# A change to a kernel

A Trainium2 kernel in raw Bass for eight cores. Each change is traced through the code before it is run; then its result is given, and at the end why.

## The kernel

This version passes the check below. Parts that the changes do not touch are left out, as marked.

~~~python
import numpy as np
from contextlib import ExitStack
import concourse.bass as bass
from concourse import mybir
# ... lines 5 to 10 stand in the diff
AX = mybir.AxisListType
P = 128
CORES = 8
B_ALL, S, D = 32, 64, 256
B = B_ALL // CORES
T = B * S
NT = T // P
T_KEYS = B_ALL * S
NT_KEYS = T_KEYS // P
KD = D // P
BPT = P // S
DEPTH = 2
LN_EPS = 1e-5
ROUND = 1.5 * 2.0 ** 23
class Stage:
    used = []
    def __init__(self, nc, name):
# ... lines 28 to 33 left out
    def sb(self, name, shape, dt=F32):
        return self.ctx.enter_context(self.nc.sbuf_tensor(f"{self.name}_{name}", shape, dt))
    def ps(self, name, shape, dt=F32):
        return self.ctx.enter_context(self.nc.psum_tensor(f"{self.name}_{name}", shape, dt))
    def sem(self, name):
        s = self.sem_ctx.enter_context(self.nc.semaphore(f"{self.name}_{name}"))
        self.sems.append(s)
        return s
# ... lines 42 to 51 left out
class Steps:
    def __init__(self, eng, sem, first=0):
        self.eng, self.sem, self.first, self.count = eng, sem, first, 0
    def __call__(self, ins):
        self.count += 1
        ins.then_inc(self.sem, 1)
        self.eng.wait_ge(self.sem, self.first + self.count)
def tile_cols(n, size=P):
    return slice(n * size, (n + 1) * size)
SMALL = (("ln_w", KD), ("ln_b", KD), ("s_in", 4 * KD), ("w_s", 4), ("smooth", 32), ("proj", 2), ("head_ln", 8), ("gates", 8), ("l1x_gain", 2 * KD))
def small_columns(name):
    names = [n for n, _ in SMALL]
    first = sum(width for _, width in SMALL[:names.index(name)])
    return slice(first, first + SMALL[names.index(name)][1])
# ... lines 66 to 73 left out
ROPE = 64
def rope_table():
    half = ROPE // 2
# ... lines 77 to 81 left out
def fp8_round(nc, link, y, yb, step, out):
    link(nc.vector.tensor_scalar(yb, y, FP8_MAX, -FP8_MAX, ALU.min, ALU.max))
    link(nc.vector.tensor_scalar(step.bitcast(U16), yb.bitcast(U16), 0x7F80, None, ALU.bitwise_and))
    link(nc.vector.tensor_scalar(step, step, 2.0 ** -6, ROUND * 2.0 ** -3, ALU.max, ALU.mult))
# ... lines 86 to 114 left out
def in_turn(steps, order, units):
    furthest, nearest = (f(ahead for _, ahead, *_ in order) for f in (max, min))
    for m in range(-furthest, units - nearest):
        for name, ahead, *part in order:
            if 0 <= m + ahead < units:
                steps[name](m + ahead, *part)
L0_TENSOR_ORDER = (("turn_normal", 1), ("project", 2, 1), ("turn_probs", 0), ("score", 1), ("mix", 0), ("out", -1), ("project", 3, 0))
L0_SCALAR_ORDER = (("turned", 1), ("copy_probs", 0), ("normals", 2, 0), ("exp", 1), ("normals", 2, 1), ("scale_out", 0))
L0_VECTOR_ORDER = (("count", 2, 0), ("quantise", -1), ("shifts", 2, 0), ("count", 2, 1), ("soft", 1), ("shifts", 2, 1), ("norm_probs", 1))
def l0_xattn(nc, a, env):
    HD = P
    NG, BLOCKS = a["l0_w"].shape[0], a["l0_w"].shape[3]
    HP = (BLOCKS - 4) // 2
    SCALE = float(1.0 / np.sqrt(HD))
    X, HT, CT, ident = env.X, env.HT, env.CT, env.ident
    NORMS = HP + 1
    UNITS = NG * NT
# ... lines 132 to 134 left out
    with ExitStack() as hold:
        sb = lambda name, shape, dt=F32: hold.enter_context(nc.sbuf_tensor(f"l0x_{name}", shape, dt))
# ... lines 137 to 147 left out
        with Stage(nc, "l0x") as st:
            first, second = RowNorm(st, "first"), RowNorm(st, "second")
# ... lines 150 to 159 left out
            stats, mv, var, rstd, shift = st.sb("stats", [P, 6, 6]), st.sb("mv", [P, 6, 2]), st.sb("var", [P, 6]), st.sb("rstd", [P, 6]), st.sb("shift", [P, 6])
# ... lines 161 to 163 left out
            top, total, tinv = (st.sb(s, [P, 2 * BPT]) for s in ("top", "total", "tinv"))
            y, cat = st.sb("y", [P, 2 * HP, P]), st.sb("cat", [P, DEPTH, 2 * HP, P])
            yb, pow2 = (st.sb(s, [P, 2 * HP, P], BF16) for s in ("yb", "pow2"))
            ps = st.ps("ps", [P, 8, 512])
            ps_ab = ps[:, 0:2, :].rearrange("p a (j c) -> p a j c", c=P)
            ps_n = ps[:, 2:4, :].rearrange("p b c -> p (b c)").rearrange("p (j c) -> p j c", c=P)
            ps_s = ps[:, 4, 0:2 * BPT * S].rearrange("p (a b t) -> p a b t", a=2, b=BPT)
            ps_p = ps[:, 5, 0:2 * P].rearrange("p (a c) -> p a c", a=2)
            ps_o = ps[:, 5:5 + BPT, 2 * P:2 * P + 2 * HP * S].rearrange("p b (c s) -> p b c s", s=S)
            ps_y = ps[:, 7, :].rearrange("p (n d) -> p n d", d=D)
            ps_h = ps[:, 7, :].rearrange("p (k n t) -> p k n t", k=KD, n=NT)
            names = ("ab_made", "counted", "aggregated", "prob_step", "var_made", "rstd_made", "shift_made", "normal_made", "n_turned", "qk_copied",
                     "scores_made", "soft_step", "exp_made", "probs_made", "p_turned", "p_copied", "o_made", "o_scaled", "y_step", "cat_made", "y_made", "added")
            sems = {s: st.sem(s) for s in names}
            g = lambda s: sems[s]
            of = lambda att: slice(att * NORMS, (att + 1) * NORMS)
            tile = lambda m: slice(m % NT * P, (m % NT + 1) * P)
            with st.block() as block:
                @block.sync
                def _(sp):
# ... lines 184 to 190 left out
                    sp.dma_start(CT[:, :, T:T_KEYS], ctxT[:, :, T:T_KEYS]).then_inc(rest_loaded, 16)
# ... lines 192 to 196 left out
                def _(pool):
# ... lines 198 to 206 left out
                    first.power(nc, env, pool)
                    second.power(nc, env, pool)
                    for m in range(UNITS):
# ... lines 210 to 213 left out
                def _(pe):
# ... lines 215 to 240 left out
                    def score(m):
                        pe.wait_ge(g("qk_copied"), m + 1)
                        pe.wait_ge(g("soft_step"), 2 * m)
                        for att in range(2):
                            for b in range(BPT):
                                ins = mm(ps_s[:, att, b, :], qT[:, att, b].rearrange("p h s -> p (h s)"), kT[:, att, b * S:(b + 1) * S], start=True, stop=True)
# ... lines 247 to 253 left out
                    def mix(m):
# ... lines 255 to 259 left out
                        ins.then_inc(g("o_made"), 1)
# ... lines 261 to 275 left out
                def _(act):
                    def normals(m, att):
                        act.wait_ge(g("shift_made"), 2 * m + att + 1)
# ... lines 279 to 283 left out
                        if att == 0 and m >= VALUES:
                            act.wait_ge(g("o_made"), m - VALUES + 1)
                        ins = nc.scalar.copy(value[:, m % VALUES, att, :], ps_ab[:, att, HP + 1, :])
                        ins.then_inc(g("normal_made"), 1)
                    def turned(m):
                        act.wait_ge(g("n_turned"), m + 1)
                        act.wait_ge(g("scores_made"), m)
                        for att in range(2):
                            w = ln[:, 2 * att, :]
                            nc.scalar.activation(qT[:, att], ps_n[:, 3 * att:3 * att + HP, :].rearrange("p h (b s) -> p b h s", b=BPT), ACT.Identity,
                                                 scale=w[:, 0:1], bias=w[:, 1:2])
# ... lines 295 to 297 left out
                    def exp(m):
                        act.wait_ge(g("soft_step"), 2 * m + 2)
                        nc.scalar.activation(scores[:], scores[:], ACT.Exp, scale=SCALE).then_inc(g("exp_made"), 1)
# ... lines 301 to 303 left out
                    def scale_out(m):
                        act.wait_ge(g("o_made"), m + 1)
                        act.wait_ge(g("cat_made"), m)
                        for c in range(2 * HP):
                            ins = nc.scalar.activation(y[:, c, :].rearrange("p (b s) -> p b s", s=S), ps_o[:, :, c, :], ACT.Copy,
                                                       scale=inv_smooth[:, c // HP, m // NT, c % HP:c % HP + 1])
# ... lines 310 to 320 left out
                    for k in range(KD):
                        nc.scalar.activation(HT[:, k, :], ps_h[:, k].rearrange("p n t -> p (n t)"), ACT.Identity,
                                             scale=ln_w[:, k:k + 1], bias=ln_b[:, k:k + 1]).then_inc(HT_made, 1)
                    act.wait_ge(HT_made, KD)
                    act.wait_ge(scales_made, 1)
                    def scale_in(j):
                        for k in range(KD):
                            nc.scalar.activation(x_in[:, j, k, :], HT[:, k, :], ACT.Copy, scale=inv[:, j, k:k + 1]).then_inc(x_scaled, 1)
                    scale_in(0)
                    for j in range(len(LIN)):
# ... lines 331 to 333 left out
                        for k in range(KD):
                            nc.scalar.activation(xs[:, j, k, :], x_in[:, j, k, :], ACT.Copy, scale=s_out[:, j, k:k + 1]).then_inc(xs_made, 1)
                    in_turn({"normals": normals, "turned": turned, "exp": exp, "copy_probs": copy_probs, "scale_out": scale_out}, L0_SCALAR_ORDER, UNITS)
                @block.vector
                def _(dve):
# ... lines 339 to 349 left out
                    def shifts(m, att):
# ... lines 351 to 353 left out
                        nc.vector.scalar_tensor_tensor(out=shift[:, of(att)], in0=mv[:, of(att), 0], scalar=-1.0, in1=rstd[:, of(att)],
                                                       op0=ALU.mult, op1=ALU.mult).then_inc(g("shift_made"), 1)
# ... lines 356 to 361 left out
                    def norm_probs(m):
                        dve.wait_ge(g("exp_made"), m + 1)
# ... lines 364 to 368 left out
                        tt(flat(probs[:]), flat(scores[:]), tinv[:].unsqueeze(2).to_broadcast([P, 2 * BPT, S]), ALU.mult).then_inc(g("probs_made"), 1)
                    def quantise(m):
                        dve.wait_ge(g("o_scaled"), m + 1)
                        link = Steps(dve, g("y_step"), FP8_LINKS * m)
                        fl = lambda v: v.rearrange("p c t -> p (c t)")
                        if m >= DEPTH:
                            dve.wait_ge(g("y_made"), m - DEPTH + 1)
                        fp8_round(nc, link, fl(y[:]), fl(yb[:]), fl(pow2[:]), fl(cat[:, m % DEPTH])).then_inc(g("cat_made"), 1)
# ... lines 377 to 379 left out
                    for n in range(NT):
                        first.apply(nc, dve, h[:, n, :], X, n).then_inc(h_made, 1)
# ... lines 382 to 391 left out
                    nc.vector.tensor_tensor(s_out[:], s_in.rearrange("p (j k) -> p j k", k=KD), w_s.unsqueeze(2).to_broadcast([P, len(LIN), KD]), ALU.mult).then_inc(scales_made, 1)
# ... lines 393 to 398 left out
                    dve.wait_ge(g("y_made"), UNITS)
# ... lines 400 to 423 left out
    link(nc.vector.scalar_tensor_tensor(out=x, in0=work, scalar=c, in1=x, op0=ALU.mult, op1=ALU.add))
    link(nc.vector.scalar_tensor_tensor(out=out, in0=work, scalar=-c, in1=x, op0=ALU.mult, op1=ALU.add))
# ... lines 426 to 435 left out
SUM_PIECES = 8
# ... lines 437 to 447 left out
class Ahead:
    def __init__(self, nc, a, env, sb):
        self.nc, self.a, self.env = nc, a, env
        self.w_v, self.w_k, self.k_bias, self.v_bias = sb("w_v", [P, KD, D]), sb("w_k", [P, KD, D]), sb("k_bias", [P, D]), sb("v_bias", [P, KD])
        self.stage = sb("stage", [P, 4, T_KEYS])
        self.rounded, self.mx = sb("rounded", [P, T_KEYS], BF16), sb("mx", [P, MX_WIDE], BF16)
# ... lines 454 to 459 left out
        self.sums, self.inv = sb("w_sums", [P, SUM_PIECES, 6]), sb("w_inv", [P, 6])
# ... lines 461 to 463 left out
        self.sem = {name: env.sem(f"ahead_{name}") for name in names}
    def banks(self, st):
        self.ps, self.ps_t = st.ps("ps_ahead", [P, DEPTH, V_CHUNK]), st.ps("ps_turn", [P, 8, P], BF16)
# ... lines 467 to 471 left out
    def load(self, sp):
        a, g, env = self.a, self.sem, self.env
        H = a["l1f_downT"].shape[0]
        for j, w in enumerate(("up", "gate")):
            sp.dma_start(env.l1f_up[:, :, j * H:(j + 1) * H], a[f"l1f_{w}T"].rearrange("(k p) h -> p k h", p=P)).then_inc(g["l1f_loaded"], 16)
# ... lines 477 to 488 left out
    def sync(self, sp, b):
# ... lines 490 to 493 left out
        for j, at in enumerate(L2F_LOADS_AT):
            if b == at:
                if j < 2:
                    sp.wait_ge(g["v_rounded"], 2 * (j + 1))
                else:
                    sp.wait_ge(g["whole"], 8)
# ... lines 500 to 533 left out
    TOTALS = ((0, 3), (3, 5), (5, 6))
    def total(self, pe, i):
        first, last = self.TOTALS[i]
        pe.wait_ge(self.sem["summed"], 2 * last)
# ... lines 538 to 566 left out
        for o, first in enumerate(ROUND_VALUES_AT):
# ... lines 568 to 571 left out
    def copy_values(self, act, ps, i):
        o, c = divmod(i, T_KEYS // V_CHUNK)
        act.wait_ge(self.sem["v_made"], i + 1)
        self.nc.scalar.activation(self.stage[:, o, c * V_CHUNK:(c + 1) * V_CHUNK], ps[:, i % DEPTH, :], ACT.Identity,
                                  bias=self.v_bias[:, o:o + 1]).then_inc(self.sem["v_copied"], 1)
    def half_values(self, o, half):
        return self.stage[:, o, half * MX_WIDE:(half + 1) * MX_WIDE]
    def shift_values(self, act, o, half):
# ... lines 580 to 583 left out
        self.nc.scalar.activation(v, v, ACT.Identity, scale=self.v_inv[:, o:o + 1], bias=self.shifts[:, 0:1]).then_inc(self.sem["v_shifted"], 1)
    def whole_values(self, act, o, half):
# ... lines 586 to 588 left out
        self.nc.scalar.activation(self.rounded[:, half * MX_WIDE:(half + 1) * MX_WIDE], self.half_values(o, half), ACT.Identity,
                                  bias=self.shifts[:, 1:2]).then_inc(self.sem["v_rounded"], 1)
    def ternary(self, i):
        env, j = self.env, i
        H = env.l1f_up.shape[2] // 2
# ... lines 594 to 599 left out
    def round_ternary(self, act, j, step, half):
# ... lines 601 to 604 left out
        if step == 0:
            act.wait_ge(g["scaled"], 1 + (j >= 3) + (j == 5))
            self.nc.scalar.activation(w, w, ACT.Copy, scale=self.inv[:, j:j + 1]).then_inc(g[f"ternary{j}"], 1)
        elif step == 1:
            act.wait_ge(g["cleared"], 3)
            act.wait_ge(g[f"ternary{j}"], half + 1)
            self.nc.scalar.activation(w, w, ACT.Identity, bias=self.shifts[:, 0:1]).then_inc(g[f"ternary{j}"], 1)
        else:
            act.wait_ge(g[f"ternary{j}"], half + 3)
            self.nc.scalar.activation(out, w, ACT.Sign, bias=self.shifts[:, 1:2]).then_inc(g["whole"], 1)
    def magnitude(self, act, j, step):
# ... lines 616 to 618 left out
        each, width = SUM_PIECES // w.shape[1], w.shape[1] * w.shape[2] // SUM_PIECES
        act.wait_ge(g["summed"], 2 * j + step)
# ... lines 621 to 623 left out
        ins.then_inc(g["summed"], 1)
    def copy(self, act, kind, i):
        env = self.env
# ... lines 627 to 640 left out
        for o, first in enumerate(ROUND_VALUES_AT):
# ... lines 642 to 651 left out
    def scale(self, dve, i):
        g, env = self.sem, self.env
        first, last = self.TOTALS[i]
# ... lines 655 to 658 left out
        add, floor = (1e-8, 0.0) if i == 0 else (0.0, 1e-5)
        link = Steps(dve, g["gamma_step"], 2 * i)
        link(self.nc.vector.tensor_scalar(gamma, self.ps[:, 1, 0:last - first], 1.0 / count, add, ALU.mult, ALU.add))
        link(self.nc.vector.tensor_scalar(gamma, gamma, floor, None, ALU.max))
        self.nc.vector.reciprocal(self.inv[:, first:last], gamma).then_inc(g["scaled"], 1)
    def round_values(self, dve, o, part):
        g, ts = self.sem, self.nc.vector.tensor_scalar
        s, i = self.env.v_scale[:, o:o + 1], self.v_inv[:, o:o + 1]
        link = Steps(dve, g["v_step"], 5 * o + min(part, 2))
        if part < 2:
            dve.wait_ge(g["v_copied"], (o + 1) * T_KEYS // V_CHUNK)
# ... lines 670 to 674 left out
        else:
            dve.wait_ge(g["v_shifted"], 2 * (o + 1))
            v = self.stage[:, o, :]
            ts(v, v, ROUND + 127.0, ROUND - 127.0, ALU.min, ALU.max).then_inc(g["v_clipped"], 1)
    K_LINKS = (3, 3, 3, 2)
    def round_keys(self, dve, u, part):
        g, nc = self.sem, self.nc
        tt, ts = nc.vector.tensor_tensor, nc.vector.tensor_scalar
        link = Steps(dve, g["k_step"], sum(self.K_LINKS) * u + sum(self.K_LINKS[:part]))
# ... lines 684 to 687 left out
        if part == 0:
# ... lines 689 to 691 left out
            tt(self.keys[:], self.ps[:, 0, :].rearrange("p (n d) -> p n d", d=D), self.k_bias[:].unsqueeze(1).to_broadcast([P, NT, D]), ALU.add).then_inc(g["k_read"], 1)
# ... lines 693 to 719 left out
        link = Steps(dve, g["mx_step"], sum(self.MX_LINKS) * i + sum(self.MX_LINKS[:part]))
# ... lines 721 to 738 left out
def l0_ffn(nc, a, env):
    E = a["l0f_gateT"].shape[1]
    TOTAL = a["l0f_down"].shape[0]
    ROUTED = TOTAL - a["L0_ffn_swd"].shape[0]
    TOP = 6
    GROUP = 2
# ... lines 745 to 749 left out
    PARTS, SLOT = 3, E
    rows = [min(P, TOTAL - b * P) for b in range(NB)]
    X, HT, ident, identb = env.X, env.HT, env.ident, env.identb
    with ExitStack() as hold:
        sb = lambda name, shape, dt=F32: hold.enter_context(nc.sbuf_tensor(f"l0f_{name}", shape, dt))
# ... lines 755 to 758 left out
        def load_weights(sp, i):
            first, last = i * GROUP * P, min((i + 1) * GROUP * P, TOTAL)
            sp.dma_start(up[:, i % RING, :, 0:last - first], a["l0f_up"][:, :, first:last]).then_inc(loaded[i % RING], 16)
            full = (last - first) // P
            if full:
                sp.dma_start(down[:, i % RING, 0:full, :], a["l0f_down"][first:first + full * P, :].rearrange("(r p) d -> p r d", p=P)).then_inc(loaded[i % RING], 16)
            if first + full * P < last:
                sp.dma_start(down[0:last - first - full * P, i % RING, full, :], a["l0f_down"][first + full * P:last, :]).then_inc(loaded[i % RING], 16)
# ... lines 767 to 769 left out
        with Stage(nc, "l0f_route") as st:
# ... lines 771 to 776 left out
            top, total, inv, more = (st.sb(s, [P, NT]) for s in ("top", "total", "inv", "more"))
# ... lines 778 to 780 left out
            gate_loaded, h_made, x_turned, x_copied, l_made, step, exp_made, found, one_made, parts_made, turned, copied = (st.sem(s) for s in names)
            wide = lambda v: v.unsqueeze(2).to_broadcast([P, NT, E])
            with st.block() as block:
# ... lines 784 to 818 left out
                def _(act):
# ... lines 820 to 826 left out
                    nc.scalar.activation(p[:], p[:], ACT.Exp).then_inc(exp_made, 1)
# ... lines 828 to 833 left out
                def _(dve):
# ... lines 835 to 841 left out
                    dve.wait_ge(exp_made, 1)
# ... lines 843 to 867 left out
            half, hid = (st.sb(s, [P, DEPTH, T]) for s in ("half", "hid"))
# ... lines 869 to 937 left out
def l1_xattn(nc, a, env):
    NH = 16
    HD = D // NH
# ... lines 941 to 943 left out
    X, ident, CT = env.X, env.ident, env.CT
    c_twice = env.c_twice = env.ctx.enter_context(nc.sbuf_tensor("c_twice", [P, KD, NT * BPT, 2, S], F32))
    with Stage(nc, "l1x") as st:
        wT = st.sb("wT", [P, 4, KD, D])
        row_norm = RowNorm(st, "norm")
        bias = st.sb("bias", [P, 4, D])
# ... lines 950 to 959 left out
        top, total, inv = (st.sb(s, [P, NT, NH]) for s in ("top", "total", "inv"))
        probsT, o, oT, y = st.sb("probsT", [P, NT, NH // 2, P]), st.sb("o", [P, NT, D]), st.sb("oT", [P, NT, KD, P]), st.sb("y", [P, NT, D])
        ps_first, ps_t, ps_o = st.ps("ps_first", [P, 2, 512]), st.ps("ps_t", [P, 2 * KD, P]), st.ps("ps_o", [P, NT, D])
        ps_s, ps_second = st.ps("ps_s", [P, NH, S]), st.ps("ps_second", [P, 2, 512])
# ... lines 964 to 974 left out
        Q, K, V, O = range(4)
        with st.block() as block:
            @block.sync
            def _(sp):
                for j, w, loaded in ((K, "k_img", "k_loaded"), (Q, "q", "q_loaded"), (V, "v_img", "v_loaded")):
                    sp.dma_start(wT[:, j], a[f"l1x_{w}T"].rearrange("(k p) o -> p k o", p=P)).then_inc(g(loaded), 16)
                for j, w in ((Q, "q"), (K, "k_img"), (V, "v_img"), (O, "o")):
                    sp.dma_start(bias[:, j, :], a[f"L1_xattn_{w}_b"].partition_broadcast(P)).then_inc(g("bias_loaded"), 16)
                sp.dma_start(wT[:, O], a["l1x_oT"].rearrange("(k p) o -> p k o", p=P)).then_inc(g("o_loaded"), 16)
            @block.gpsimd
            def _(pool):
# ... lines 986 to 991 left out
                nc.gpsimd.affine_select(out=head_mask[:], in_=head_mask[:], compare_op=ALU.is_ge, fill=0.0, base=0,
                                        pattern=[[-HD, HH]], channel_multiplier=1).then_inc(g("masked"), 1)
                pool.wait_ge(g("masked"), 3)
                nc.gpsimd.affine_select(out=head_mask[:], in_=head_mask[:], compare_op=ALU.is_ge, fill=0.0, base=HD - 1,
                                        pattern=[[HD, HH]], channel_multiplier=-1).then_inc(g("masked"), 1)
                row_norm.power(nc, env, pool)
                for k in range(KD):
                    nc.gpsimd.tensor_copy(c_twice[:, k], CT[:, k, 0:NT * P].rearrange("p (b s) -> p b s", s=S).unsqueeze(2).to_broadcast([P, NT * BPT, 2, S])).then_inc(g("c_copied"), 1)
# ... lines 1000 to 1003 left out
            def _(pe):
# ... lines 1005 to 1037 left out
                def mix(n):
# ... lines 1039 to 1046 left out
                    ins.then_inc(g("o_made"), 1)
# ... lines 1048 to 1091 left out
            def _(act):
# ... lines 1093 to 1098 left out
                def exp(n):
                    act.wait_ge(g("soft_step"), 2 * n + 2)
                    nc.scalar.activation(scores[:, n], scores[:, n], ACT.Exp, scale=float(SCALE)).then_inc(g("exp_made"), 1)
# ... lines 1102 to 1104 left out
                def copy_mix(n):
                    act.wait_ge(g("o_made"), n + 1)
                    nc.scalar.copy(o[:, n, :], ps_o[:, n, :]).then_inc(g("o_copied"), 1)
# ... lines 1108 to 1125 left out
            def _(dve):
# ... lines 1127 to 1135 left out
                def spread_values(n):
                    dve.wait_ge(g("v_made"), n + 1)
                    tt(values[:, n], ps_v[n], bias[:, 2:3, :].to_broadcast([P, BPT, D]), ALU.add).then_inc(g("value_step"), 1)
# ... lines 1139 to 1143 left out
                def scale(n):
# ... lines 1145 to 1160 left out
                def norm_probs(n):
                    link = Steps(dve, g("norm_step"), 2 * n)
                    dve.wait_ge(g("exp_made"), n + 1)
# ... lines 1164 to 1166 left out
                def add(n):
                    dve.wait_ge(g("y_made"), n + 1)
                    tt(y[:, n, :], ps_y[n], bias[:, 3, :], ALU.add).then_inc(g("y_read"), 1)
# ... lines 1170 to 1200 left out
def l2_ffn(nc, a, env):
    H = a["l2f_outT"].shape[0]
    HK = H // P
    X, identb = env.X, env.identb
    upT, downT, gamma = env.l2f_up, env.l2f_down, env.l2f_gamma
    with Stage(nc, "l2f") as st:
# ... lines 1207 to 1212 left out
        bias = st.sb("bias", [P, 2 * H])
# ... lines 1214 to 1227 left out
        with st.block() as block:
# ... lines 1229 to 1232 left out
            def _(sp):
                sp.dma_start(bias[:, 0:H], a["L2_ffn_gate_b"].partition_broadcast(P)).then_inc(bias_loaded, 16)
                sp.dma_start(bias[:, H:2 * H], a["L2_ffn_val_b"].partition_broadcast(P)).then_inc(bias_loaded, 16)
                sp.dma_start(out_bias[:], a["L2_ffn_out_b"].partition_broadcast(P)).then_inc(bias_loaded, 16)
            @block.vector
            def _(dve):
                row_norm.count(nc, dve, X)
                def round_x(n, p):
                    link = Steps(dve, x_step, n * X_LINKS)
# ... lines 1242 to 1245 left out
                def round_inter(n, p):
                    link = Steps(dve, i_step, n * I_LINKS)
                    link(nc.vector.tensor_scalar(scales[:, n, 0:2], gamma[:, 0:2], x_stat[:, p, 1:2], None, ALU.mult))
                    dve.wait_ge(gate_summed, n + 1)
                    nc.vector.scalar_tensor_tensor(out=gate[:], in0=ps_gate[:], scalar=scales[:, n, 0:1], in1=bias[:, 0:H],
                                                   op0=ALU.mult, op1=ALU.add).then_inc(gate_made, 1)
                    dve.wait_ge(val_summed, n + 1)
                    nc.vector.scalar_tensor_tensor(out=val[:], in0=ps_val[:], scalar=scales[:, n, 1:2], in1=bias[:, H:2 * H],
# ... lines 1254 to 1334 left out
class LowRank:
    LOADS = 7
    def __init__(self, nc, a, env):
        self.nc, self.a = nc, a
        self.ctx = env.ctx.enter_context(ExitStack())
        sb = lambda name, shape, dt=F32: self.ctx.enter_context(nc.sbuf_tensor(f"l3x_{name}", shape, dt))
        self.QC, self.KVC, self.HD, self.NH = a["L3_xattn_W_dq"].shape[1], a["L3_xattn_W_kvc"].shape[1], 128, a["l3x_uq"].shape[1]
# ... lines 1342 to 1345 left out
        raw = lambda name, width: self.ctx.enter_context(nc.sbuf_tensor(f"l3x_{name}", [self.HD, self.NH, width], F32))
# ... lines 1347 to 1370 left out
    def copy(self, act, ps, heads):
        for h in heads:
            slot, half = h % self.PLACES, slice(h % 2 * self.KVC, (h % 2 + 1) * self.KVC)
# ... lines 1374 to 1378 left out
def l1_ffn(nc, a, env):
    H = a["l1f_downT"].shape[0]
    HK = H // P
    X, ident = env.X, env.ident
    upT, downT, gamma = env.l1f_up, env.l1f_down, env.l1f_gamma
    low = env.low_rank = LowRank(nc, a, env)
    with Stage(nc, "l1f") as st:
# ... lines 1386 to 1394 left out
        with st.block() as block:
# ... lines 1396 to 1402 left out
            def _(pe):
# ... lines 1404 to 1414 left out
                for b in range(HK):
                    for first, ps, read, done in ((0, ps_up, silu_made, up_made), (H, ps_gate, hidden_made, gate_made)):
                        if b >= DEPTH:
                            pe.wait_ge(read, b - DEPTH + 1)
                        for k in range(KD):
                            ins = nc.tensor.matmul(ps[:, b % DEPTH, 0:T], upT[:, k, first + b * P:first + (b + 1) * P], xT[:, k, :], start=(k == 0), stop=(k == KD - 1))
# ... lines 1421 to 1425 left out
            def _(act):
                act.wait_ge(x_turned, 1)
                nc.scalar.copy(xT[:].rearrange("p k (n t) -> p n k t", t=P), ps_x[:]).then_inc(x_copied, 1)
                for b in range(HK):
# ... lines 1430 to 1432 left out
                    nc.scalar.activation(act_up[:, b % DEPTH, :], ps_up[:, b % DEPTH, 0:T], ACT.Silu, scale=gamma[:, 0:1]).then_inc(silu_made, 1)
            @block.vector
            def _(dve):
                row_norm.count(nc, dve, X)
                for n in range(NT):
                    row_norm.apply(nc, dve, xh[:, n, :], X, n).then_inc(xh_made, 1)
                nc.vector.tensor_tensor(out_scale[:], gamma[:, 2:3], env.gates[:, 5:6], ALU.mult).then_inc(scale_made, 1)
                for b in range(HK):
                    dve.wait_ge(silu_made, b + 1)
                    dve.wait_ge(gate_made, b + 1)
                    if b >= DEPTH:
                        dve.wait_ge(down_made, b - DEPTH + 1)
                    nc.vector.scalar_tensor_tensor(out=hidden[:, b % DEPTH, :], in0=ps_gate[:, b % DEPTH, 0:T], scalar=gamma[:, 1:2], in1=act_up[:, b % DEPTH, :],
                                                   op0=ALU.mult, op1=ALU.mult).then_inc(hidden_made, 1)
                dve.wait_ge(scale_made, 1)
                dve.wait_ge(down_made, HK)
# ... lines 1449 to 1455 stand in the diff
    for m in range(units):
        at = m * (T_KEYS // L2_BANK) % L2_BANKS
        long_first = at == L2_BANKS - 2
        widths = (2, 1, 1) if long_first else (1, 2, 1)
        firsts = (0, 2, 3) if long_first else (2, 0, 3)
        for k, (width, first) in enumerate(zip(widths, firsts)):
            banks = [(at + b) % L2_BANKS for b in range(width)]
            assert banks == list(range(banks[0], banks[0] + width))
            all_pieces.append((first * L2_BANK, width * L2_BANK, banks[0], max(last[b] for b in banks)))
            for b in banks:
                last[b] = L2_PIECES * m + k + 1
            at += width
    return all_pieces
def l2_xattn(nc, a, env):
    NH, HD, PARTS = L2_HEADS, L2_HEAD, L2_PARTS
    ROWS = PARTS * HD
    QSCALE = float(1.0 / np.sqrt(HD))
    X, ident, identb = env.X, env.ident, env.identb
    with ExitStack() as hold:
        sb = lambda name, shape, dt=F32: hold.enter_context(nc.sbuf_tensor(f"l2x_{name}", shape, dt))
        PAIR, BASE = 2, L2_BASE
        NB2 = NH // PAIR
        QT, KT, V, v_scale = sb("QT", [P, NB2, T], BF16), env.KT, env.V, env.v_scale
        q_scale, minus_q_scale = sb("q_scale", [P, NT, NH]), sb("minus_q_scale", [P, NT, NH])
        w_p = sb("w_p", [P, KD, D])
        p_bias = sb("p_bias", [P, D])
        with Stage(nc, "l2x_queries") as st:
            norm = RowNorm(st, "norm")
            w_q, bias = st.sb("w_q", [P, KD, D]), st.sb("bias", [P, D])
            xh, xT = st.sb("xh", [P, NT, D]), st.sb("xT", [P, KD, T])
            qk, scale, inv = st.sb("qk", [P, NT, D]), st.sb("scale", [P, NT, NH]), st.sb("inv", [P, NT, NH])
            parts_wide = st.sb("parts", [P, NT, NH, BASE], BF16)
            parts = parts_wide[:, :, :, 0:ROWS].rearrange("p n h (a d) -> p (n h) a d", d=HD)
# ... lines 1489 to 1494 left out
            with st.block() as block:
                @block.sync
                def _(sp):
                    sp.dma_start(w_q[:], a["L2_xattn_Wq"].rearrange("(k p) o -> p k o", p=P)).then_inc(loaded, 16)
                    sp.dma_start(bias[:], a["L2_xattn_bq"].partition_broadcast(P)).then_inc(loaded, 16)
# ... lines 1500 to 1537 left out
                def _(dve):
                    tt, ts = nc.vector.tensor_tensor, nc.vector.tensor_scalar
                    link = Steps(dve, step)
                    heads = qk[:].rearrange("p n (h d) -> p (n h) d", d=HD)
                    flat = lambda v: v[:].rearrange("p n h -> p (n h)")
                    wide = lambda v: flat(v).unsqueeze(2).to_broadcast([P, NT * NH, HD])
# ... lines 1544 to 1547 left out
                    link(tt(qk[:], ps_q[:], bias[:].unsqueeze(1).to_broadcast([P, NT, D]), ALU.add))
                    link(ts(qk[:], qk[:], QSCALE, None, ALU.mult))
                    link(nc.vector.tensor_reduce(flat(scale), heads, AX.X, ALU.max, apply_absolute_value=True))
                    link(ts(scale[:], scale[:], 1.0 / 127.0, LEAST, ALU.mult, ALU.max))
                    link(nc.vector.reciprocal(inv[:], scale[:]))
                    link(tt(heads, heads, wide(inv), ALU.mult))
                    link(ts(qk[:], qk[:], ROUND, -ROUND, ALU.add, ALU.add))
                    link(ts(qk[:], qk[:], 127.0, -127.0, ALU.min, ALU.max))
                    link(nc.vector.tensor_copy(q_scale[:], scale[:]))
                    link(ts(minus_q_scale[:], scale[:], -1.0, None, ALU.mult))
                    dve.wait_ge(cleared, 1)
                    for part in range(PARTS):
                        link(nc.vector.tensor_copy(parts[:, :, part, :], heads))
                    dve.sem_inc(parts_made, 1)
        out = sb("out", [P, NT, D])
        with Stage(nc, "l2x") as st:
            WIDE, TURNS_OUT = T_KEYS // 2, L2_LAG + 1
            HT8 = NT_KEYS // 2
# ... lines 1566 to 1577 stand in the diff
            read_by = lambda m, j: L2_PIECES * (m + 1) if j else L2_PIECES * m + (1 if pieces[L2_PIECES * m][1] == WIDE else 2)
            larger_found = st.sem("larger_found")
            with st.block() as block:
                @block.sync
                def _(sp):
                    for m in range(UNITS):
                        p = m % TURNS_OUT
# ... lines 1585 to 1603 stand in the diff
                        h, n = divmod(m, NT)
                        rows = slice(h % PAIR * BASE, (h % PAIR + 1) * BASE)
                        first, width, bank, free_after = pieces[L2_PIECES * m + k]
                        if free_after > 0:
                            pe.wait_ge(exp_made, free_after)
                        for c in range(0, width, L2_BANK):
                            ins = nc.tensor.matmul(bank_of(bank, width)[:, c:c + L2_BANK], QT[rows, h // PAIR, n * P:(n + 1) * P],
                                                   KT[rows, h // PAIR, first + c:first + c + L2_BANK], start=True, stop=True)
                        ins.then_inc(s_made, 1)
                    def mix(m):
# ... lines 1614 to 1639 stand in the diff
                def _(dve):
                    def find(m, k):
# ... lines 1642 to 1668 stand in the diff
            turned, scaled, y_made, y_read, added = (st.sem(s) for s in ("turned", "scaled", "y_made", "y_read", "added"))
            with st.block() as block:
                @block.tensor
                def _(pe):
                    for k in range(KD):
                        for n in range(NT):
                            ins = nc.tensor.transpose(ps_t[:, k, n * P:(n + 1) * P], out[:, n, k * P:(k + 1) * P], ident[:])
                    ins.then_inc(turned, 1)
                    pe.wait_ge(scaled, KD)
                    for n in range(NT):
                        for k in range(KD):
                            ins = nc.tensor.matmul(ps_y[:, n, :], oT[:, k, n * P:(n + 1) * P], w_p[:, k, :], start=(k == 0), stop=(k == KD - 1))
                    ins.then_inc(y_made, 1)
                @block.scalar
                def _(act):
                    act.wait_ge(turned, 1)
                    for k in range(KD):
                        nc.scalar.activation(oT[:, k, :], ps_t[:, k, :], ACT.Copy, scale=v_scale[:, k:k + 1]).then_inc(scaled, 1)
                @block.vector
                def _(dve):
                    dve.wait_ge(y_made, 1)
                    nc.vector.tensor_tensor(y[:], ps_y[:], p_bias[:].unsqueeze(1).to_broadcast([P, NT, D]), ALU.add).then_inc(y_read, 1)
                    dve.wait_ge(y_read, 1)
                    nc.vector.scalar_tensor_tensor(out=X[:], in0=y[:], scalar=env.gates[:, 2:3], in1=X[:], op0=ALU.mult, op1=ALU.add).then_inc(added, 1)
def l3_xattn(nc, a, env):
    low = env.low_rank
    QC, KVC, HD, NH, LR, HALF, q_up, v_out = low.QC, low.KVC, low.HD, low.NH, low.LR, ROPE // 2, low.q_up, low.v_out
    LOOKBACK = 8
    SCALE = float(1.0 / np.sqrt(HD + ROPE).astype(np.float32))
    BIG = 1e30
    X, ident, CT = env.X, env.ident, env.CT
    with Stage(nc, "l3x") as st:
# ... lines 1701 to 1717 left out
        top, total, inv = (st.sb(s, [P, NT, NH]) for s in ("top", "total", "inv"))
        probsT, oT = st.sb("probsT", [P, NT, NH // 2, P]), st.sb("oT", [P, NT, NH // 2, P])
        ps = st.ps("ps", [P, 8, 512])
        two_banks = lambda bank, width: ps[:, bank:bank + 2, :].rearrange("p b c -> p (b c)").rearrange("p (h c) -> p h c", c=width)
        q_bank = lambda n, half: 2 if n > 0 or half > 0 else 0
        ps_s, ps_T = two_banks(0, S), two_banks(4, P)
# ... lines 1724 to 1728 left out
        names = ("indexed", "masked", "converted", "xh_made", "x_turned", "x_copied", "low_made", "low_copied",
                 "key_step", "key_made", "key_turned", "keys_copied", "values_made", "values_spread", "q_made", "rope_step",
                 "q_copied", "q_roped", "q_turned", "qT_copied", "mask_step", "masks_made", "scores_made", "s_read", "soft_step", "norm_step", "exp_made",
                 "probs_made", "p_turned", "p_copied", "o_made", "o_copied", "y_made", "added")
        sems = {s: st.sem(s) for s in names}
        g = lambda s: sems[s]
        wide_heads = lambda v, heads=NH: v.unsqueeze(1).to_broadcast([P, heads, v.shape[1]])
        wide_keys = lambda v: v.unsqueeze(2).to_broadcast([P, NH, S])
        heads_of = lambda half: slice(half * NH // 2, (half + 1) * NH // 2)
        with st.block() as block:
# ... lines 1739 to 1749 left out
            def _(pe):
                mm = nc.tensor.matmul
                def project_queries(n, half):
# ... lines 1753 to 1755 left out
                    bank, width = q_bank(n, half), NH // 2 * LR
                    for c in range(2):
                        ins = mm(ps[:, bank + c, :], qcT[:, tile_cols(n)], q_up[:].rearrange("c h r -> c (h r)")[:, half * width + c * 512:half * width + (c + 1) * 512],
# ... lines 1759 to 1768 left out
                def score(n):
                    if n > 0:
                        pe.wait_ge(g("s_read"), n)
                    for half in range(2):
                        pe.wait_ge(g("qT_copied"), 2 * n + half + 1)
                        for h in range(half * NH // 2, (half + 1) * NH // 2):
                            for b in range(BPT):
                                ins = mm(ps_s[b * S:(b + 1) * S, h, :], qT[:, n, h, b * S:(b + 1) * S], keysT[:, n * P + b * S:n * P + (b + 1) * S], start=True, stop=True)
# ... lines 1777 to 1786 left out
                def mix(n):
                    pe.wait_ge(g("p_copied"), n + 1)
                    for bank in range(2):
                        pairs_of = slice(bank * NH // 4, (bank + 1) * NH // 4)
# ... lines 1791 to 1793 left out
                        ins.then_inc(g("o_made"), 1)
# ... lines 1795 to 1844 left out
            def _(act):
# ... lines 1846 to 1851 left out
                def exp(n):
                    act.wait_ge(g("soft_step"), 3 * n + 3)
                    nc.scalar.activation(scores[n], scores[n], ACT.Exp).then_inc(g("exp_made"), 1)
# ... lines 1855 to 1857 left out
                def copy_mix(n):
                    for bank in range(2):
                        act.wait_ge(g("o_made"), 2 * n + bank + 1)
                        pairs_of = slice(bank * NH // 4, (bank + 1) * NH // 4)
# ... lines 1862 to 1884 left out
            def _(dve):
# ... lines 1886 to 1895 left out
                link = Steps(dve, g("mask_step"))
# ... lines 1897 to 1936 left out
                def soft(n):
# ... lines 1938 to 1940 left out
                    tt(scores[n], ps_s, wide_heads(scaled_good[:, n, :]), ALU.mult).then_inc(g("s_read"), 1)
# ... lines 1942 to 1945 left out
                def norm_probs(n):
                    dve.wait_ge(g("exp_made"), n + 1)
# ... lines 1948 to 1968 left out
def l3_ffn(nc, a, env):
    H = a["L3_ffn_w_gate"].shape[0]
    HK = H // P
    X, identb = env.X, env.identb
# ... lines 1973 to 2075 left out
class Env:
    def __init__(self, nc, a, ctx):
        sb = lambda name, shape, dt=F32: ctx.enter_context(nc.sbuf_tensor(name, shape, dt))
        self.sem = lambda name: ctx.enter_context(nc.semaphore(name))
        self.stored = self.sem("stored")
        self.X = sb("X", [P, NT, D])
# ... lines 2082 to 2092 left out
        sb = lambda name, shape, dt=F32: self.ctx.enter_context(nc.sbuf_tensor(name, shape, dt))
# ... lines 2094 to 2102 left out
        self.V, self.v_scale = sb("V", [P, NT_KEYS, D], BF16), sb("v_scale", [P, KD])
# ... lines 2104 to 2109 left out
        env = Env(nc, a, ctx)
# ... lines 2111 to 2165 left out
~~~

## The check

Each version is built for the chip and then run in the instruction-level simulator with its race detector on. The run must end, and the outputs must be finite and agree with the reference within bounds. A version can fail by a data race, a semaphore race, a deadlock, NaN or inf, wrong values, a read of memory that it has not written, or a refusal by the build. The simulator fills memory that was never written with NaN and refuses most reads of bytes that still belong to an earlier tile.

## Change 1, to the kernel above

~~~diff
--- before.py
+++ after.py
@@ -5,6 +5,7 @@
 F32 = mybir.dt.float32
 BF16 = mybir.dt.bfloat16
 I32 = mybir.dt.int32
+I16 = mybir.dt.int16
 U16 = mybir.dt.uint16
 ALU = mybir.AluOpType
 ACT = mybir.ActivationFunctionType
@@ -1449,7 +1450,8 @@
                 nc.vector.scalar_tensor_tensor(out=X[:], in0=ps_y[:, :, 0:D], scalar=out_scale[:], in1=X[:], op0=ALU.mult, op1=ALU.add).then_inc(added, 1)
 L2_LAG = 2
 L2_TENSOR_ORDER = (("score", 1, 2), ("score", 2, 0), ("score", 2, 1), ("mix", -L2_LAG))
-L2_VECTOR_ORDER = (("find", 1, 2), ("quantise", 0, 0), ("quantise", 0, 1), ("find", 2, 0), ("find", 2, 1), ("finish", -L2_LAG))
+L2_VECTOR_ORDER = (("find", 1, 2), ("largest", 1), ("widen", 0, 0), ("widen", 0, 1), ("find", 2, 0), ("find", 2, 1), ("finish", -L2_LAG))
+L2_GROUP, L2_WHOLE_DEPTH = 4, 3
 L2_BANKS, L2_BANK, L2_PIECES = 7, 512, 3
 def score_pieces(units):
     last, all_pieces = [0] * L2_BANKS, []
@@ -1566,12 +1568,13 @@
             UNITS = NH * NT
             pieces = score_pieces(UNITS)
             LN255 = float(np.log(255.0))
-            e, r, rT = env.l1f_up, st.sb("r", [P, TURNS_OUT, T_KEYS], BF16), st.sb("rT", [P, TURNS_OUT, NT_KEYS, P], BF16)
+            whole = env.l1f_up[:].rearrange("p a b -> p (a b)").bitcast(I16).rearrange("p (d t) -> p d t", t=T_KEYS)
+            r, rT = st.sb("r", [P, TURNS_OUT, T_KEYS], BF16), st.sb("rT", [P, TURNS_OUT, NT_KEYS, P], BF16)
             top, larger, shift = st.sb("top", [P, DEPTH, L2_PIECES]), st.sb("larger", [P, DEPTH]), st.sb("shift", [P, DEPTH])
-            sums, total = st.sb("sums", [P, DEPTH, NT, L2_PIECES]), st.sb("total", [P, NT])
-            ps_s, ps_o = st.ps("ps_s", [P, L2_BANKS * L2_BANK]), st.ps("ps_o", [P, NT, 2 * HD])
-            names = ("s_made", "topped", "shift_made", "exp_made", "rounded", "o_made", "summed", "out_made")
-            s_made, topped, shift_made, exp_made, rounded, o_made, summed, out_made = (st.sem(s) for s in names)
+            sums, total, ln255 = st.sb("sums", [P, DEPTH, NT, L2_GROUP, L2_PIECES]), st.sb("total", [P, NT, L2_GROUP]), st.sb("ln255", [P, 1])
+            ps_s, ps_o = st.ps("ps_s", [P, L2_BANKS * L2_BANK]), st.ps("ps_o", [P, NT, L2_GROUP * HD])
+            names = ("constant_made", "s_made", "topped", "shift_made", "exp_made", "widened", "o_made", "summed", "out_made")
+            constant_made, s_made, topped, shift_made, exp_made, widened, o_made, summed, out_made = (st.sem(s) for s in names)
             turned = [[st.sem(f"turned{p}{j}") for j in range(2)] for p in range(TURNS_OUT)]
             half = lambda j: slice(j * WIDE, (j + 1) * WIDE)
             bank_of = lambda bank, width: ps_s[:, bank * L2_BANK:bank * L2_BANK + width]
@@ -1585,19 +1588,11 @@
                         if m >= TURNS_OUT:
                             sp.wait_ge(o_made, m - TURNS_OUT + 1)
                         for j in range(2):
-                            sp.wait_ge(rounded, 2 * m + j + 1)
+                            sp.wait_ge(widened, 2 * m + j + 1)
                             sp.dma_start_transpose(rT[:, p, j * HT8:(j + 1) * HT8, :], r[:, p, half(j)]).then_inc(turned[p][j], 16)
                 @block.gpsimd
                 def _(pool):
-                    for m in range(UNITS):
-                        h, n = divmod(m, NT)
-                        p = slice(m % DEPTH, m % DEPTH + 1)
-                        pool.wait_ge(topped, L2_PIECES * (m + 1))
-                        nc.gpsimd.tensor_scalar(larger[:, p], top[:, m % DEPTH, 0:1], top[:, m % DEPTH, 1:2], top[:, m % DEPTH, 2:3], ALU.max, ALU.max).then_inc(larger_found, 1)
-                        if m >= DEPTH:
-                            pool.wait_ge(exp_made, L2_PIECES * (m - DEPTH + 1))
-                        pool.wait_ge(larger_found, m + 1)
-                        nc.gpsimd.tensor_scalar(shift[:, p], larger[:, p], minus_q_scale[:, n, h:h + 1], LN255, ALU.mult, ALU.add).then_inc(shift_made, 1)
+                    nc.gpsimd.memset(ln255[:], LN255).then_inc(constant_made, 1)
                 @block.tensor
                 def _(pe):
                     def score(m, k):
@@ -1614,26 +1609,37 @@
                         h, n = divmod(m, NT)
                         for j in range(2):
                             pe.wait_ge(turned[m % TURNS_OUT][j], 16 * (m // TURNS_OUT + 1))
-                        if n == 0:
-                            pe.wait_ge(out_made, h)
+                        group, of_group = divmod(h, L2_GROUP)
+                        if n == 0 and of_group == 0:
+                            pe.wait_ge(out_made, group)
                         for t in range(NT_KEYS):
-                            ins = nc.tensor.matmul(ps_o[:, n, 0:HD], rT[:, m % TURNS_OUT, t, :], V[:, t, h * HD:(h + 1) * HD], start=(t == 0), stop=(t == NT_KEYS - 1))
+                            ins = nc.tensor.matmul(ps_o[:, n, of_group * HD:(of_group + 1) * HD], rT[:, m % TURNS_OUT, t, :], V[:, t, h * HD:(h + 1) * HD], start=(t == 0), stop=(t == NT_KEYS - 1))
                         ins.then_inc(o_made, 1)
                     in_turn({"score": score, "mix": mix}, L2_TENSOR_ORDER, UNITS)
                 @block.scalar
                 def _(act):
                     def exp(m, k):
                         h, n = divmod(m, NT)
+                        group, of_group = divmod(h, L2_GROUP)
                         first, width, bank, _ = pieces[L2_PIECES * m + k]
                         if k == 0:
-                            if m >= DEPTH:
-                                act.wait_ge(rounded, 2 * (m - DEPTH + 1))
+                            if m >= L2_WHOLE_DEPTH:
+                                act.wait_ge(widened, 2 * (m - L2_WHOLE_DEPTH + 1))
                             act.wait_ge(shift_made, m + 1)
-                            if n == 0 and h >= DEPTH:
-                                act.wait_ge(summed, 3 * (h - DEPTH + 1))
-                        nc.scalar.activation(e[:, m % DEPTH, first:first + width], bank_of(bank, width), ACT.Exp, scale=q_scale[:, n, h:h + 1],
-                                             bias=shift[:, m % DEPTH:m % DEPTH + 1], accum_out=sums[:, h % DEPTH, n, k:k + 1]).then_inc(exp_made, 1)
+                            if n == 0 and of_group == 0 and group >= DEPTH:
+                                act.wait_ge(summed, 3 * (group - DEPTH + 1))
+                        nc.scalar.activation(whole[:, m % L2_WHOLE_DEPTH, first:first + width], bank_of(bank, width), ACT.Exp, scale=q_scale[:, n, h:h + 1],
+                                             bias=shift[:, m % DEPTH:m % DEPTH + 1], accum_out=sums[:, group % DEPTH, n, of_group, k:k + 1]).then_inc(exp_made, 1)
+                    def move(m):
+                        h, n = divmod(m, NT)
+                        p = slice(m % DEPTH, m % DEPTH + 1)
+                        if m >= DEPTH:
+                            act.wait_ge(exp_made, L2_PIECES * (m - DEPTH + 1))
+                        act.wait_ge(larger_found, m + 1)
+                        nc.scalar.activation(shift[:, p], larger[:, p], ACT.Identity, scale=minus_q_scale[:, n, h:h + 1], bias=ln255[:, 0:1]).then_inc(shift_made, 1)
+                    act.wait_ge(constant_made, 1)
                     for m in range(UNITS):
+                        move(m)
                         for k in range(L2_PIECES):
                             exp(m, k)
                 @block.vector
@@ -1642,27 +1648,35 @@
                         _, width, bank, _ = pieces[L2_PIECES * m + k]
                         dve.wait_ge(s_made, L2_PIECES * m + k + 1)
                         if m >= DEPTH and k == 0:
+                            dve.wait_ge(larger_found, m - DEPTH + 1)
+                        nc.vector.tensor_reduce(top[:, m % DEPTH, k:k + 1], bank_of(bank, width), AX.X, ALU.max).then_inc(topped, 1)
+                    def largest(m):
+                        p = slice(m % DEPTH, m % DEPTH + 1)
+                        dve.wait_ge(topped, L2_PIECES * (m + 1))
+                        if m >= DEPTH:
                             dve.wait_ge(shift_made, m - DEPTH + 1)
-                        nc.vector.tensor_reduce(top[:, m % DEPTH, k:k + 1], bank_of(bank, width), AX.X, ALU.max).then_inc(topped, 1)
-                    def quantise(m, j):
+                        nc.vector.tensor_reduce(larger[:, p], top[:, m % DEPTH, :], AX.X, ALU.max).then_inc(larger_found, 1)
+                    def widen(m, j):
                         dve.wait_ge(exp_made, read_by(m, j))
                         if m >= TURNS_OUT:
                             dve.wait_ge(turned[m % TURNS_OUT][j], 16 * (m // TURNS_OUT))
-                        nc.vector.tensor_scalar(r[:, m % TURNS_OUT, half(j)], e[:, m % DEPTH, half(j)], ROUND, -ROUND, ALU.add, ALU.add).then_inc(rounded, 1)
+                        nc.vector.tensor_copy(r[:, m % TURNS_OUT, half(j)], whole[:, m % L2_WHOLE_DEPTH, half(j)]).then_inc(widened, 1)
                     def finish(m):
-                        h, n = divmod(m, NT)
-                        if n < NT - 1:
+                        group, of_group = divmod(m, NT * L2_GROUP)
+                        if of_group < NT * L2_GROUP - 1:
                             return
-                        link = Steps(dve, summed, 3 * h)
-                        if h > 0:
-                            dve.wait_ge(out_made, h)
-                        link(nc.vector.tensor_reduce(total[:], sums[:, h % DEPTH], AX.X, ALU.add))
+                        link = Steps(dve, summed, 3 * group)
+                        if group > 0:
+                            dve.wait_ge(out_made, group)
+                        link(nc.vector.tensor_reduce(total[:], sums[:, group % DEPTH], AX.X, ALU.add))
                         link(nc.vector.reciprocal(total[:], total[:]))
                         link(nc.vector.tensor_scalar(total[:], total[:], LEAST, None, ALU.max))
-                        dve.wait_ge(o_made, (h + 1) * NT)
-                        nc.vector.tensor_tensor(out[:, :, h * HD:(h + 1) * HD], ps_o[:, :, 0:HD], total[:].unsqueeze(2).to_broadcast([P, NT, HD]),
-                                                ALU.mult).then_inc(out_made, 1)
-                    in_turn({"find": find, "quantise": quantise, "finish": finish}, L2_VECTOR_ORDER, UNITS)
+                        dve.wait_ge(o_made, m + 1)
+                        cols = slice(group * L2_GROUP * HD, (group + 1) * L2_GROUP * HD)
+                        by_head = lambda v: v.rearrange("p n (h d) -> p n h d", d=HD)
+                        nc.vector.tensor_tensor(by_head(out[:, :, cols]), by_head(ps_o[:]),
+                                                total[:].unsqueeze(3).to_broadcast([P, NT, L2_GROUP, HD]), ALU.mult).then_inc(out_made, 1)
+                    in_turn({"find": find, "largest": largest, "widen": widen, "finish": finish}, L2_VECTOR_ORDER, UNITS)
         with Stage(nc, "l2x_out") as st:
             oT, y = st.sb("oT", [P, KD, T]), st.sb("y", [P, NT, D])
             ps_t, ps_y = st.ps("ps_t", [P, KD, T]), st.ps("ps_y", [P, NT, D])
~~~

### Trace

1. The hunks in order.
 - Imports: adds `I16`.
 - Orders: `largest` is new on the vector queue, `widen` replaces `quantise`; `L2_GROUP, L2_WHOLE_DEPTH = 4, 3`.
 - Buffers: `whole` is an int16 view of `env.l1f_up`; `sums` is [P,2,NT,4,3], `total` [P,NT,4], `ln255` [P,1], `ps_o` [P,NT,4*HD]; semaphores `constant_made` and `widened`.
 - SP waits on `widened`. GpSimd keeps one memset.
 - PE `mix` writes column group `of_group`; `out_made` is now counted per group.
 - ACT `exp` writes `whole`; the new `move` makes `shift`.
 - DVE: `find`, `largest`, `widen`, `finish`.

2. Sizes. T = 8*64 = 512, NT = 4, T_KEYS = 2048. Does `whole` fit in `l1f_up`? The old `e[:, m % DEPTH, first:first + width]` indexed 2 rows of at least 2048 elements. Those elements held exponentials to be rounded, so an fp32 buffer is implied, though its declaration is left out. Two rows of 2048 fp32 are 16384 bytes, or four int16 slots of 4096 bytes; slots 0 to 2 are used. A flattened size that is no multiple of 2048 would fail the rearrange, and the width of H is not printed. The size-changing bitcast also rests on unseen code.

3. PSUM space. `ps_s` takes 7*512 fp32, seven banks. `ps_o` takes 4*4*HD fp32. The value of `L2_HEAD` is not printed, but `PAIR * BASE` rows must fit 128 partitions. HD = 16 gives 1024 bytes and HD = 32 gives 2048 bytes; either fits the eighth bank.

4. Several heads now stay in one bank while later `start=True` matmuls run there. Does that destroy them? The Trainium skill's page on PSUM states that the first matmul of a group clears the written bits of the whole bank, not the data. PE runs each 16-matmul chain to its end before the next `mix`, so no open group loses its bits. Finished columns keep their data.

5. Reuse of `ps_o`. Unit 15 is the last of group 0. `finish(15)` waits `o_made, m + 1` = 16, reads the bank and raises `out_made` to 1. `mix(16)` has n = 0, of_group = 0 and waits `out_made, 1`. No PE write therefore meets the DVE read. With NH a multiple of 4, the last unit ends a group, and the same wait covers it.

6. `top`. `find(2, 0)` writes slot 0, last read by `largest(0)`; it waits `larger_found, 1`. `largest(m)` waits `topped, 3*(m+1)`; finds are issued in order (m,0), (m,1), (m,2), with (m,2) just before `largest(m)`. The wait formerly on `shift_made` covered the GpSimd reader, which is gone. Ordered.

7. `larger` and `shift`. `largest(2)` overwrites slot 0 after `shift_made >= 1`, which is `move(0)` completed. `move(2)` overwrites `shift` slot 0 after `exp_made >= 3`, all of `exp(0)`. `exp(m, 0)` waits `shift_made, m + 1`, so the read after the write on ACT is covered by a semaphore. `ln255` is written by GpSimd and ACT waits `constant_made, 1` before any `move`.

8. Removed waits in the GpSimd block: `topped`, `exp_made` and `larger_found`. The first moved to `largest`, the other two to `move`. `larger_found` keeps its name and is raised by DVE alone.

9. `whole`. `exp(3, 0)` writes slot 0, read by `widen(0, *)`; it waits `widened, 2*(3-3+1)` = 2. At unit 10 it waits 16, both halves of unit 7 in slot 1. For the read, `widen(m, 0)` waits `read_by`: with widths 1,2,1 the second piece covers columns 0 to 1023, so 3m+2; with 2,1,1 the first does, so 3m+1. Half 1 waits 3(m+1). Each half is complete.

10. `r` and `rT`. `widen(3, j)` waits `turned[0][j]` at 16, the transpose of unit 0. SP waits `widened, 2m+j+1`, and `o_made, m-2` before slot reuse. Each `turned` semaphore has one DMA in flight at a time, because the next one needs the widen that waited for it.

11. `sums`. `finish(15)` reduces group 0 with no `exp_made` wait of its own. Can it read early? On the same queue `widen(15, 1)` ran two iterations earlier after waiting 48, all pieces of unit 15. For reuse, `exp(32, 0)` waits `summed, 3`, the three links of group 0. `total` is rewritten only after `out_made, group`. Closed by these waits.

12. Deadlock, first trips. DVE iteration -2: `find(0,0)`, `find(0,1)`. Iteration -1: `find(0,2)`, `largest(0)`, `find(1,0)`, `find(1,1)`. ACT can then run `move(0)` and `exp(0, *)`. PE iteration 0 needs `score(1,2)` in bank 0 and waits `exp_made, 1`, available. DVE iteration 0 takes `find(1,2)`, `largest(1)`, `widen(0)`. `score(2,0)` uses bank 1 and needs `exp_made` 2; `score(2,1)` uses banks 2 and 3 and needs 3.

13. Middle and end. At iteration m, `largest(m+1)` needs `move(m-1)`, which needs `exp(m-3)` and `largest(m-1)`, both earlier; the ACT work ahead of it, `exp(m-2)`, needs `widen(m-5)`. Scores of m+2 need `exp(m)`, released by `largest(m)` in iteration m-1. `finish(15)` in iteration 17 needs `mix(15)`, in PE iteration 17 before `mix(16)`. The tail drains with `finish(UNITS-1)` in iteration UNITS+1. No cycle is found.

14. PSUM bank conflicts between `find` and `exp`. `exp(m)` follows every `find(m)` through `larger_found`, and a bank is rewritten only after `free_after` exps. Two engines never hold one bank.

15. Operand shapes. The last multiply has out [P,4,4,HD], one PSUM input and one SBUF broadcast; three free dimensions at most, and two after merging. The Trainium skill allows one PSUM tensor input on VectorE. Reducing `sums[:, group % DEPTH]` over its last axis gives [P,4,4], matching `total`.

16. Values. `ROUND` addition is gone; rounding is left to the fp32-to-int16 conversion of the ACT write. The Trainium skill does not say how that conversion rounds. If it rounds to nearest, the integers 0 to 255 match the old ones, and `tensor_copy` to bf16 is exact there. If it truncates, probabilities drop by half a step on average. The range itself is safe, since the peak is 255. `accum_out` stays fp32 and still sums unrounded values, as in the old code.

17. Weighing. No race, deadlock or stale read follows from the printed lines. The riskiest new access is the reuse of `whole`, closed by `act.wait_ge(widened, 2 * (m - L2_WHOLE_DEPTH + 1))`. What remains is the int16 conversion (wrong values) and the bitcast (build refusal), neither settled on the page. The forecast is a pass.

Verdict before the run: it passes the check (chance of passing: 77 in 100).

### Result

The version passed the check. It also gave the right result on a Trainium2 chip.

## Why change 1 passed

A near version failed with a data race:

~~~text
PsumBankConflict: PSUM bank conflict (core 0): PE WRITE(l2x_ps_o) and the earlier DVE READ(l2x_ps_o) both use PSUM bank 7, partitions 0-31, and nothing orders them: the earlier instruction is DVE instruction #921 and engine PE is only synchronized with DVE instructions through #913.
Prior Instruction I-6445 : DVE TensorTensor wait:S[l2x_o_made]>=8 out=[dt.float32@l2x_out_set:[[512, 128], [256, 2], [1, 64]]] in=[dt.float32@l2x_ps_o_set:[[256, 128], [1, 128]], dt.float32@l2x_total_set:[[8, 128], [1, 8], [0, 16]]] op=AluOpType.mult  update:S[l2x_out_made]++1
[cut]
~~~

From that version to this one:

~~~diff
--- before.py
+++ after.py
@@ -1573,5 +1573,5 @@
             top, larger, shift = st.sb("top", [P, DEPTH, L2_PIECES]), st.sb("larger", [P, DEPTH]), st.sb("shift", [P, DEPTH])
             sums, total, ln255 = st.sb("sums", [P, DEPTH, NT, L2_GROUP, L2_PIECES]), st.sb("total", [P, NT, L2_GROUP]), st.sb("ln255", [P, 1])
-            ps_s, ps_o = st.ps("ps_s", [P, L2_BANKS * L2_BANK]), st.ps("ps_o", [P, DEPTH, NT, L2_GROUP * HD])
+            ps_s, ps_o = st.ps("ps_s", [P, L2_BANKS * L2_BANK]), st.ps("ps_o", [P, NT, L2_GROUP * HD])
             names = ("constant_made", "s_made", "topped", "shift_made", "exp_made", "widened", "o_made", "summed", "out_made")
             constant_made, s_made, topped, shift_made, exp_made, widened, o_made, summed, out_made = (st.sem(s) for s in names)
@@ -1611,8 +1611,8 @@
                             pe.wait_ge(turned[m % TURNS_OUT][j], 16 * (m // TURNS_OUT + 1))
                         group, of_group = divmod(h, L2_GROUP)
-                        if n == 0 and of_group == 0 and group >= DEPTH:
-                            pe.wait_ge(out_made, group - DEPTH + 1)
+                        if n == 0 and of_group == 0:
+                            pe.wait_ge(out_made, group)
                         for t in range(NT_KEYS):
-                            ins = nc.tensor.matmul(ps_o[:, group % DEPTH, n, of_group * HD:(of_group + 1) * HD], rT[:, m % TURNS_OUT, t, :], V[:, t, h * HD:(h + 1) * HD], start=(t == 0), stop=(t == NT_KEYS - 1))
+                            ins = nc.tensor.matmul(ps_o[:, n, of_group * HD:(of_group + 1) * HD], rT[:, m % TURNS_OUT, t, :], V[:, t, h * HD:(h + 1) * HD], start=(t == 0), stop=(t == NT_KEYS - 1))
                         ins.then_inc(o_made, 1)
                     in_turn({"score": score, "mix": mix}, L2_TENSOR_ORDER, UNITS)
@@ -1675,5 +1675,5 @@
                         cols = slice(group * L2_GROUP * HD, (group + 1) * L2_GROUP * HD)
                         by_head = lambda v: v.rearrange("p n (h d) -> p n h d", d=HD)
-                        nc.vector.tensor_tensor(by_head(out[:, :, cols]), by_head(ps_o[:, group % DEPTH]),
+                        nc.vector.tensor_tensor(by_head(out[:, :, cols]), by_head(ps_o[:]),
                                                 total[:].unsqueeze(3).to_broadcast([P, NT, L2_GROUP, HD]), ALU.mult).then_inc(out_made, 1)
                     in_turn({"find": find, "largest": largest, "widen": widen, "finish": finish}, L2_VECTOR_ORDER, UNITS)
~~~

The easiest place to break is the handover of `ps_o` between groups. A group is NT * L2_GROUP = 2 * 4 = 8 units. `finish(7)` waits `o_made` 8, reads the whole of `ps_o` on VectorE and raises `out_made`; `mix(8)` then writes the same bank from TensorE. In this version `if n == 0 and of_group == 0:` with `pe.wait_ge(out_made, group)` makes `mix(8)` wait for `out_made` 1, so the read ends before the write begins.

The near version shows what that wait prevents. It gave `ps_o` a `DEPTH` axis and waited only when `group >= DEPTH`, so group 1 had no wait on `out_made`. Its two halves of 128 fp32 make 256 fp32, or 1024 bytes, inside one 2 KiB bank. The message names VectorE's multiply with `l2x_o_made` at least 8, reading 128 of a 256-element row in bank 7, against an unordered TensorE write, likely that of `mix(8)`. Separate columns did not help.

The deciding rule is stated by the message and by the Trainium skill's PSUM page: two engines must not be in one bank and quadrant at once, even at different addresses.

Keeping four heads in that bank is sound, because each 16-matmul chain finishes before the next starts, and `start=True` clears bits, not data.

The trace in hindsight. Step 5 decided it, with the right wait but wrong numbers.

- Step 2, "T = 8*64 = 512, NT = 4": B = 32 // 8 = 4, so T = 256 and NT = 2.
- Step 3, "HD = 16 gives 1024 bytes and HD = 32 gives 2048": 512 and 1024; the message shows HD = 16.
- Step 5, "Unit 15 is the last of group 0": unit 7 is; `finish(7)` waits for `o_made` 8 and raises `out_made` to 1, which frees `mix(8)`. `mix(16)` waits for `out_made` 2.
- Step 11, "`finish(15)` reduces group 0" and "`exp(32, 0)` waits `summed, 3`": `finish(7)` does, and `exp(16, 0)` waits.
- Step 15, "out [P,4,4,HD]" and "[P,4,4]": [P,2,4,16] and [P,2,4].

Steps 2 and 16 rested on unprinted facts. The result settles that the int16 view builds and that the conversion stays within the bounds, not its rounding mode.

To carry over. When a PSUM accumulator is shared by several heads or double-buffered, compute its bytes per partition: if both halves lie in one 2 KiB bank and share a quadrant, the matmul writer must wait for the other engine's read of the previous group, although the columns differ.
